# A change to a kernel

A Trainium2 kernel in raw Bass. Each change is traced through the code before it is run; then its result is given, and at the end why.

## The inputs

From the reference program:

~~~python
kernel_name = 'mk_metaformer_d1_conv_nhwc512_r4_652646'
~~~

The reference program's inputs, by name, type and shape:

~~~text
x: float32 [1, 32, 128, 128]
L0_conv_z2: float32 [1, 32, 128, 128]
L0_conv_z3: float32 [1, 32, 128, 128]
L0_conv_ln1_w: float32 [32]
L0_conv_ln1_b: float32 [32]
L0_conv_ln2_w: float32 [32]
L0_conv_ln2_b: float32 [32]
L0_conv_ln3_w: float32 [32]
L0_conv_ln3_b: float32 [32]
L0_conv_ln5_w: float32 [32]
L0_conv_ln5_b: float32 [32]
L0_conv_l1_w: float32 [32, 32]
L0_conv_l1_b: float32 [32]
L0_conv_l2_w: float32 [32, 32]
L0_conv_l2_b: float32 [32]
L0_conv_l3_w: float32 [32, 32]
L0_conv_l3_b: float32 [32]
L0_conv_l4_w: float32 [32, 32]
L0_conv_l4_b: float32 [32]
L0_conv_l5_w: float32 [32, 32]
L0_conv_l5_b: float32 [32]
L0_conv_g1_w: float32 [32, 32]
L0_conv_g1_b: float32 [32]
L0_conv_g2_w: float32 [32, 32]
L0_conv_g2_b: float32 [32]
L0_conv_g3_w: float32 [32, 32]
L0_conv_g3_b: float32 [32]
L0_conv_g4_w: float32 [32, 32]
L0_conv_g4_b: float32 [32]
L0_conv_g5_w: float32 [32, 32]
L0_conv_g5_b: float32 [32]
L0_ffn_W_g: float32 [128, 8]
L0_ffn_w1: float32 [8, 128, 512]
L0_ffn_b1: float32 [8, 512]
L0_ffn_w2: float32 [8, 512, 128]
L0_ffn_b2: float32 [8, 128]
~~~

## The kernel

This version passes the check below. Parts that the changes do not touch are left out, as marked.

~~~python
from contextlib import ExitStack
import concourse.bass as bass
from concourse import mybir
ALU = mybir.AluOpType
ACT = mybir.ActivationFunctionType
F32 = mybir.dt.float32
BF16 = mybir.dt.bfloat16
I32 = mybir.dt.int32
AX = mybir.AxisListType
P = 128
C = 32
Q = P // C
CH = P // Q
NCH = 4
SLOTS = 10
NA = 9
GROUPS = [(0, 5), (5, 7), (7, 9), (9, 10)]
E_ = 8
F = 512
K_ = F // P
TOP = 2
HALF = C + E_ - 2
TILES = 2 * HALF
RING = 8
SIDE = 8
ROW = P + SIDE
WIDE = P + ROW
RS_, BIAS_, P_LO, P_HI, TO_B, TO_OUT = range(6)
NOWHERE = 8000
EPS_C, EPS = 1e-6, 1e-5
def build(nc, x, z2, z3, conv_w, conv_b, ln_p, W_g, w1, b1, w2, b2, out):
    with ExitStack() as ctx:
        def sb(name, shape, dt=F32):
            return ctx.enter_context(nc.sbuf_tensor(name, shape, dt))
        def sem(name):
            return ctx.enter_context(nc.semaphore(name))
        bank = [ctx.enter_context(nc.psum_tensor(f"bank{i}", [P, 512], F32)) for i in range(8)]
        XR = sb("XR", [P, C, ROW])
        X = XR[:, :, SIDE:ROW]
        XRi = XR[:].rearrange("p c w -> p (c w)").bitcast(I32).rearrange("p (c w) -> p c w", c=C)
        Z23 = sb("Z23", [P, 2, C, P])
        Z2, Z3 = Z23[:, 0], Z23[:, 1]
        ZA = sb("ZA", [P, C, P])
        ZB = sb("ZB", [P, C, P])
        ZD = sb("ZD", [P, P, C])
        p2T = sb("p2T", [P, C, P])
        p3T = sb("p3T", [P, C, P])
        z12, z13 = Z2, Z3
        R = sb("R", [P, SLOTS, Q, C])
        RS = sb("RS", [P, SLOTS, Q, C])
        lnp = sb("lnp", [P, 4, 2])
        lnb = sb("lnb", [P, 96])
        braw = sb("braw", [96, C])
        BD = sb("BD", [P, NA, Q, C])
        ldif = sb("ldif", [P, 3])
        blkd = sb("blkd", [P, 3, P])
        ZDf = ZD[:].rearrange("p a b -> p (a b)")
        bsum = ZDf[0:96, 0:P]
        bhi = ZDf[0:96, 2048:2048 + P // 2].bitcast(BF16)
        bmid = ZDf[0:96, 3072:3072 + P // 2].bitcast(BF16)
        BB = sb("BB", [96, P], BF16)
        pick3 = sb("pick3", [96, P], BF16)
        ident = sb("ident", [P, P])
        blk = sb("blk", [P, P])
        cen = sb("cen", [P, P])
        sq = sb("sq", [P, 2, 512])
        sd = sb("sd", [P, 2, 512])
        rn = sb("rn", [P, 2, 512])
        sg = sb("sg", [P, 2, 256])
        epsc = sb("epsc", [P, 1])
        onec = sb("onec", [P, 1])
        bn = sb("bn", [P, C, 6])
        st = sb("st", [P, 8, C])
        mu = sb("mu", [P, P])
        var = sb("var", [P, P])
        rsd = sb("rsd", [P, P])
        sig5 = ZA[:].rearrange("p a b -> p (a b)").rearrange("p (j c) -> p j c", c=C)
        Zt = ZB[:].rearrange("p a b -> p (a b)").rearrange("p (j c) -> p j c", c=C)
        T5 = p2T
        elu_b = p3T[:].rearrange("p a b -> p (a b)")[:, 0:2048].rearrange("p (k n f) -> p k n f", k=2, n=2)
        um, ue = elu_b[:, 0], elu_b[:, 1]
        Z1_ACT = 24
        PIECES = 2
        NZ = 16
        cen_bank = [0, 1, 4, 5, 6, 7]
        proj_bank = [6, 7, 4, 5]
        BIASES = [(5, 7, 6, 0), (7, 9, 6, 256), (9, 10, 7, 0), (4, 5, 7, 128), (0, 4, 5, 0)]
        NORM = [1, 2, 3, 0, 0]
        w1s = Z2.rearrange("p c j -> p (c j)")
        w2s = Z3.rearrange("p c j -> p (c j)")
        b1r = sb("b1r", [E_ * K_, P])
        b1T = sb("b1T", [P, E_ * K_])
        b2s = sb("b2s", [P, E_ * P])
        XT = p2T
        BH = p3T[:].rearrange("p a b -> p (a b)").bitcast(BF16)[:, 0:P * C].rearrange("p (r n) -> p r n", n=C)
        AW = sb("AW", [P, 2, HALF, C], BF16)
        count_r = ZDf.bitcast(BF16)[:, 0:P * C].rearrange("p (r n) -> p r n", n=C)
        wg = sb("wg", [P, E_])
        wg_cen = sb("wg_cen", [P, 32])
        lgT = sb("lgT", [P, 2, 4 * P])
        mean_p = sb("mean_p", [P, P])
        ZAf = ZA[:].rearrange("p a b -> p (a b)")
        rt = ZAf.rearrange("p (k n) -> p k n", k=8)
        te = ZB[:].rearrange("p a b -> p (a b)")[:, 0:TILES * E_].rearrange("p (t e) -> p t e", e=E_)
        rs_ = sb("rs_", [P, 14, C])
        pp = sb("pp", [P, 6, C])
# ... lines 107 to 134 left out
        xrows = nc.dram_tensor("xrows", (C * P + 1, ROW), F32)
        brows = nc.dram_tensor("brows", (HALF * P, WIDE), F32)
        g_in = [sem(f"g_in{i}") for i in range(RING)]
        b_in = [sem(f"b_in{i}") for i in range(RING)]
        sct = [sem(f"sct{i}") for i in range(RING)]
        s = {n: sem(n) for n in (
            "w_in xr_out tbn tst trs wg_in wg_sum wg_set xl_bias txl txlc wgz lgt lgc lgx rt_ dd ds rex es ep2 pg p_set side_set blank_set blank_out wk rank vmm aw_set ve idx_set te_set cst b1_in b1_turned b1_set count_set "
            "ftx fxn fxc fw1 fm1 fad fge fm2 fyb fy").split()}
        s |= {n: sem(n) for n in (
            "ones_set r_zero diag_in lnp_in braw_in bd_in x_in z2a_in z2b_in z3_in "
            "consts lnb_set bd_set bias_mm bsum_set b_step bb_set rs_set mh_set "
            "cenz sqz varz lnz rnz zn z_one z_plus "
            "pr2 sg2 gate2 pr3 sg3 gate3 "
            "xbn xst xrs z1 z1a z1_bias amu acen asq avar ars anorm "
            "t1 t1c t1d pra sga gata g5mm g5s tz tzc tzd ein einc "
            "t5 t5c t5d cen5 sq5 var5 ln5 rn5 norm5 pr5 u5 um5 ue5 y5 x2 out_done").split()}
        block = ctx.enter_context(nc.Block())
        x_v = x.rearrange("a c i j -> i (a c) j")
        out_rows = out.rearrange("a c i j -> (a c i) j")
        def rsqrt(act, out, v, ready, count, done, before):
            act.wait_ge(s[ready], count)
            act.activation(out, v, ACT.Ln).then_inc(s[done], 1)
            act.wait_ge(s[done], before + 1)
            act.activation(out, out, ACT.Exp, scale=-0.5).then_inc(s[done], 1)
        def z1(eng, a, b, signal):
            eng.wait_ge(s["xrs"], 2)
            for c in range(a, b):
                eng.tensor_scalar(ZA[:, c, :], X[:, c, :], st[:, 2, c:c + 1], st[:, 6, c:c + 1],
                                  ALU.subtract, ALU.mult).then_inc(s[signal], 1)
        T5_DVE = (1, 4)
        def t5_copied(eng, n):
            by_dve = sum(t <= n for t in T5_DVE)
            if n in T5_DVE:
                eng.wait_ge(s["t5d"], by_dve)
            else:
                eng.wait_ge(s["t5c"], n + 1 - by_dve)
        def elu_exp(act, n):
            act.wait_ge(s["um5"], n + 1)
            if n >= 2:
                act.wait_ge(s["y5"], n - 1)
            act.activation(ue[:, n % 2, :], um[:, n % 2, :], ACT.Exp).then_inc(s["ue5"], 1)
        def elu_add(dve, n):
            U = sig5[:, 16 * n:16 * n + 16, :].rearrange("p j c -> p (j c)")
            dve.wait_ge(s["ue5"], n + 1)
            dve.scalar_tensor_tensor(U, ue[:, n % 2, :], -1.0, U, ALU.add, ALU.max).then_inc(s["y5"], 1)
        def x_add(pool, n):
            pool.wait_ge(s["y5"], n + 1)
            xs = X[:, :, 16 * n:16 * n + 16].rearrange("p c j -> p j c")
            pool.tensor_tensor(xs, xs, sig5[:, 16 * n:16 * n + 16, :], ALU.add).then_inc(s["x2"], 1)
        def row_stats(dve, eps, tag, base):
            me, mo, ve, vo = bn[:, :, 1], bn[:, :, 4], bn[:, :, 2], bn[:, :, 5]
            dve.tensor_tensor(st[:, 0, :], me, mo, ALU.add).then_inc(s[tag], 1)
            dve.tensor_tensor(st[:, 1, :], me, mo, ALU.subtract).then_inc(s[tag], 1)
            dve.tensor_tensor(st[:, 3, :], ve, vo, ALU.add).then_inc(s[tag], 1)
            dve.wait_ge(s[tag], base + 3)
            dve.tensor_scalar(st[:, 2, :], st[:, 0, :], 0.5, None, ALU.mult)
            dve.scalar_tensor_tensor(st[:, 4, :], st[:, 1, :], 0.25, st[:, 1, :], ALU.mult, ALU.mult)\
                .then_inc(s[tag], 1)
            dve.tensor_scalar(st[:, 7, :], st[:, 3, :], 1.0 / P, eps, ALU.mult, ALU.add).then_inc(s[tag], 1)
            dve.wait_ge(s[tag], base + 5)
            dve.tensor_tensor(st[:, 5, :], st[:, 7, :], st[:, 4, :], ALU.add).then_inc(s[tag], 1)
        def past(eng, signal, n):
            if n > 0:
                eng.wait_ge(signal, n)
        def load_experts(eng, expert_of, quad):
            _, vals = nc.values_load_multi_w_load_instructions(
                tile_e[0:1, 4 * quad:4 * quad + 4], engines=(eng.engine,), min_val=0, max_val=E_ - 1,
                skip_runtime_bounds_check_because="the table's entries are a count of 0 to 8, cut at 7")
            expert_of[quad] = vals
        def tiles(eng, expert_of, *stages):
            for first in (0, HALF):
                for t in range(first - 3, first + HALF):
                    for quad in range(TILES // 4):
                        if quad not in expert_of and 4 * quad <= t + 3 < 4 * quad + 4:
                            load_experts(eng, expert_of, quad)
                    for stage, ahead in stages:
                        if first <= t + ahead < first + HALF:
                            stage(t + ahead)
        def reused(t):
            return 16 * (t // RING)
        def busy_work(pe, n):
            for _ in range(n):
                pe.matmul(bank[3][:, :], blk[:], RS[:, 0:4].rearrange("p s q c -> p (s q c)"), start=True, stop=True)
        def logits(pe, h):
            pe.wait_ge(s["txlc"], 4 * h + 4)
            for g in range(4):
                c = 16 * h + 4 * g
                mm = pe.matmul(bank[6 + h][32 * g:32 * g + 32, :], wg_cen[:],
                               XT[:, c:c + 4, :].rearrange("p c i -> p (c i)"), start=True, stop=True)
            mm.then_inc(s["lgt"], 1)
        def logits_turned(pe, h):
            pe.wait_ge(s["lgc"], h + 1)
            for v in range(4):
                mm = pe.transpose(bank[1 + h][:, v * P:(v + 1) * P], lgT[:, h, v * P:(v + 1) * P], ident[:])
            mm.then_inc(s["lgx"], 1)
        @block.sync
        def _(sp):
            for h in range(0, C, C // 2):
                for q in range(Q):
                    sp.dma_start(Z2[q * C:(q + 1) * C, h:h + C // 2, :], z2[0, :, q * C + h:q * C + h + C // 2, :])\
                        .then_inc(s["z2b_in" if h else "z2a_in"], 16)
            sp.wait_ge(s["r_zero"], 2)
            for q in range(Q):
# ... lines 238 to 247 left out
            sp.dma_start(b1r[:], b1.rearrange("e (k f) -> (e k) f", k=K_)).then_inc(s["b1_in"], 16)
            sp.dma_start(wg[:], W_g).then_inc(s["wg_in"], 16)
            sp.dma_start(b2s[:], b2.rearrange("e h -> (e h)").partition_broadcast(P)).then_inc(s["w_in"], 16)
            sp.wait_ge(s["blank_set"], 3)
            sp.dma_start(brows.ap().rearrange("(t p) w -> p t w", p=P),
                         blank[:].unsqueeze(1).to_broadcast([P, HALF, WIDE])).then_inc(s["blank_out"], 16)
            sp.dma_start(xrows.ap()[C * P:C * P + 1, :], blank[0:1, P:WIDE]).then_inc(s["blank_out"], 16)
            sp.wait_ge(s["ein"], 8)
            sp.dma_start(w1s.rearrange("p (e f) -> p e f", e=E_), w1.rearrange("e h f -> h e f")).then_inc(s["w_in"], 16)
            sp.dma_start(w2s.rearrange("p (e k h) -> p e k h", e=E_, h=P), w2.rearrange("e (k p) h -> p e k h", p=P))\
# ... lines 258 to 273 left out
        def _(pool):
# ... lines 275 to 297 left out
            pool.wait_ge(s["b_step"], 1)
            pool.tensor_tensor(bsum, bsum, bhi[:], ALU.subtract).then_inc(s["b_step"], 1)
            pool.wait_ge(s["b_step"], 2)
            pool.tensor_copy(bmid[:], bsum).then_inc(s["b_step"], 1)
            pool.wait_ge(s["b_step"], 3)
            pool.tensor_tensor(bsum, bsum, bmid[:], ALU.subtract).then_inc(s["b_step"], 1)
            pool.wait_ge(s["z_one"], 1)
            for g in range(NZ):
# ... lines 306 to 308 left out
            for k in range(NCH):
                d = slice(k * CH, (k + 1) * CH)
                pool.wait_ge(s["amu"], 2 * k + 2)
                pool.tensor_tensor(ZA[:, :, d], ZA[:, :, d], mu[:, d].unsqueeze(1).to_broadcast([P, C, CH]),
                                   ALU.subtract).then_inc(s["acen"], 1)
            pool.wait_ge(s["acen"], NCH)
            pool.wait_ge(s["ars"], 2)
# ... lines 316 to 320 left out
            for n in range(7):
                x_add(pool, n)
            pool.wait_ge(s["ein"], 8)
            pool.iota(count_r, pattern=[[1, P], [0, C]], base=0, channel_multiplier=0, **imp)\
                .then_inc(s["count_set"], 1)
# ... lines 326 to 341 left out
            def gather(t):
                if t >= RING:
                    pool.wait_ge(sct[t % RING], reused(t))
                pool.indirect_dma_start(out=ring[:, t % RING, P:WIDE], out_offset=None, in_=xrows.ap(),
                                        in_offset=bass.IndirectOffsetOnAxis(ap=idx[:, t:t + 1], axis=0))\
                    .then_inc(g_in[t % RING], 16)
            def scatter(t):
                pool.wait_ge(s["fy"], t + 1)
                if t < HALF:
                    pool.indirect_dma_start(
                        out=brows.ap(), in_=ring[:, t % RING, :], in_offset=None,
                        out_offset=bass.IndirectOffsetOnAxis(ap=ringi[:, t % RING, P + TO_B:P + TO_B + 1], axis=0),
                        bounds_check=HALF * P - 1, oob_is_err=False).then_inc(sct[t % RING], 16)
                else:
                    pool.indirect_dma_start(
                        out=out_rows, in_=ring[:, t % RING, ROW:WIDE], in_offset=None,
                        out_offset=bass.IndirectOffsetOnAxis(ap=ringi[:, t % RING, P + TO_OUT:P + TO_OUT + 1], axis=0),
                        bounds_check=C * P - 1, oob_is_err=False).then_inc(sct[t % RING], 16)
# ... lines 360 to 369 left out
        def _(pe):
            def centre(g):
                pe.wait_ge(s["z2a_in" if g < 4 else "z2b_in" if g < 8 else "z3_in"], 64)
                if g == 3:
                    pe.wait_ge(s["bsum_set"], 1)
                    pe.wait_ge(s["rs_set"], 5)
                if g >= 6:
                    pe.wait_ge(s["zn"], g - 5)
                pe.matmul(bank[cen_bank[g % 6]][:, :], cen[:], Z23[:, g // 8, 4 * (g % 8):4 * (g % 8) + 4, :]
                          .rearrange("p i j -> p (i j)"), start=True, stop=True).then_inc(s["cenz"], 1)
            pe.wait_ge(s["consts"], 1)
            centre(0)
# ... lines 382 to 385 left out
            for n, (a, b, bk, col) in enumerate(BIASES):
                rows, lhsT = (96, lnb[:]) if n == 2 else (P, blkd[:, NORM[n], :])
                pe.matmul(bank[bk][0:rows, col:col + (b - a) * P], lhsT,
                          R[:, a:b].rearrange("p s q c -> p (s q c)"), start=True, stop=True).then_inc(s["bias_mm"], 1)
            for g in range(NZ):
                if 0 < g < NZ - 2:
# ... lines 392 to 397 left out
            def proj(z, tag, a, m, before):
                if before + m >= 4:
                    pe.wait_ge(s["gate2"], min(16, before + m - 3))
                    if before + m - 3 > 16:
                        pe.wait_ge(s["gate3"], before + m - 3 - 16)
                if before + m < 4:
                    pe.wait_ge(s["zn"], (11, 12, 15, 16)[m])
                pe.wait_ge(s["z_plus"], before // 2 + m // 2 + 1)
                pe.wait_ge(s["rs_set"], 6)
                o = bank[proj_bank[m % 4]]
                for h in range(2):
                    mm = pe.matmul(o[:, 256 * h:256 * h + 256], z[:, 2 * m + h, :],
                                   RS[:, a:a + 2].rearrange("p s q c -> p (s q c)"), start=True, stop=True)
                mm.then_inc(s["pr" + tag], 1)
            for m in range(16):
                proj(Z2, "2", 5, m, 0)
            for m in range(16):
                proj(Z3, "3", 7, m, 16)
            def t1(k):
                pe.wait_ge(s["anorm"], k + 1)
                for h in range(2):
                    n = 2 * k + h
                    if n >= 2:
                        pe.wait_ge(s["t1c" if n % 2 == 0 else "t1d"], n // 2)
                    for v in range(4):
                        j0 = (4 * n + v) * 4
                        mm = pe.transpose(bank[n % 2][:, v * P:(v + 1) * P],
                                          ZD[:, j0:j0 + 4, :].rearrange("p j c -> p (j c)"), ident[:])
                    mm.then_inc(s["t1"], 1)
            for k in range(NCH):
                t1(k)
            pe.wait_ge(s["b1_in"], 16)
            pe.wait_ge(s["t1c"], 4)
            pe.transpose(bank[0][:, 0:E_ * K_], b1r[:], ident[0:E_ * K_, 0:E_ * K_]).then_inc(s["b1_turned"], 1)
            pe.wait_ge(s["wg_in"], 16)
            pe.wait_ge(s["t1d"], 4)
            pe.matmul(bank[1][:, 0:E_], mean_p[:], wg[:], start=True, stop=True).then_inc(s["wg_sum"], 1)
            for n in range(C):
                pe.wait_ge(s["t1c" if n // 4 % 2 == 0 else "t1d"], n // 8 + 1)
                if n >= 4:
                    pe.wait_ge(s["gata"], n - 3)
                else:
                    pe.wait_ge(s["gate3"], 13 + n)
                pe.wait_ge(s["rs_set"], 6)
                pe.matmul(bank[proj_bank[n % 4]][:, :], ZB[:, n, :], RS[:, 0:4].rearrange("p s q c -> p (s q c)"),
                          start=True, stop=True).then_inc(s["pra"], 1)
                g = n // 4
                if n % 4 == 0:
                    if g >= 2:
                        pe.wait_ge(s["g5s"], g - 1)
                mm = pe.matmul(bank[2 + g % 2][:, (n % 4) * P:(n % 4 + 1) * P], ZB[:, n, :],
                               RS[:, 4].rearrange("p q c -> p (q c)"), start=True, stop=True)
                if n % 4 == 3:
                    mm.then_inc(s["g5mm"], 1)
            pe.wait_ge(s["gata"], C)
            for n in range(-2, 8):
                if n < 6:
                    t = n + 2
                    if t >= 2:
                        pe.wait_ge(s["tzc" if t % 2 == 0 else "tzd"], t // 2)
                    else:
                        pe.wait_ge(s["b1_set"], 1)
                        pe.wait_ge(s["wg_set"], 1)
                    for v in range(4):
                        mm = pe.transpose(bank[t % 2][:, v * P:(v + 1) * P], z13[:, 4 * t + v, :], ident[:])
                    mm.then_inc(s["tz"], 1)
                if n >= 0:
                    pe.wait_ge(s["tzc" if n % 2 == 0 else "tzd"], n // 2 + 1)
                    if n >= 4:
                        pe.wait_ge(s["einc"], n - 3)
                    for v in range(4):
                        c = 4 * n + v
                        o = bank[4 + n % 4][:, v * P:(v + 1) * P]
                        pe.matmul(o, p2T[:, c, :], z12[:, c, :], start=True, stop=False)
                        mm = pe.matmul(o, ZDf[:, c * P:(c + 1) * P], p3T[:, c, :], start=False, stop=True)
                    mm.then_inc(s["ein"], 1)
            def t5(n):
                if n:
                    t5_copied(pe, n - 1)
                else:
                    pe.wait_ge(s["einc"], 8)
                for v in range(4):
                    mm = pe.transpose(bank[0][:, v * P:(v + 1) * P],
                                      Zt[:, 16 * n + 4 * v:16 * n + 4 * v + 4, :].rearrange("p j c -> p (j c)"),
                                      ident[:])
                mm.then_inc(s["t5"], 1)
            def centre5(n):
                t5_copied(pe, n)
                if n >= 3:
                    pe.wait_ge(s["norm5"], n - 2)
                pe.matmul(bank[1 + n % 3][:, :], cen[:], T5[:, 4 * n:4 * n + 4, :].rearrange("p a b -> p (a b)"),
                          start=True, stop=True).then_inc(s["cen5"], 1)
            def var5(n):
                pe.wait_ge(s["sq5"], n + 1)
                if n >= 2:
                    pe.wait_ge(s["ln5"], n - 1)
                pe.matmul(bank[4 + n % 2][:, :], blk[:], sq[:, n % 2, :], start=True, stop=True).then_inc(s["var5"], 1)
            def proj5(n):
                pe.wait_ge(s["norm5"], n + 1)
                if n >= 2:
                    pe.wait_ge(s["u5"], n - 1)
                o = bank[6 + n % 2]
                pe.wait_ge(s["bb_set"], 3)
                pe.matmul(o[:, :], pick3[:], BB[:, :].unsqueeze(1).to_broadcast([96, 4, P]),
                          start=True, stop=False)
                for v in range(4):
                    mm = pe.matmul(o[:, v * P:(v + 1) * P], T5[:, 4 * n + v, :], RS[:, 9].rearrange("p q c -> p (q c)"),
                                   start=False, stop=(v == 3))
                mm.then_inc(s["pr5"], 1)
            for n in range(-2, 9):
                for stage, ahead in ((t5, 2), (centre5, 1), (var5, 0), (proj5, -1)):
# ... lines 509 to 511 left out
            for n in range(8):
# ... lines 513 to 515 left out
                for v in range(4):
                    mm = pe.transpose(bank[4 + n % 2][:, v * P:(v + 1) * P], X[:, 4 * n + v, :], ident[:])
                mm.then_inc(s["txl"], 1)
                if n == 5:
                    logits(pe, 0)
# ... lines 521 to 528 left out
            for n in range(C):
# ... lines 530 to 533 left out
                mm = pe.matmul(bank[0][:, 0:2 * HALF], BH[:, :, n], AW[:, :, :, n].rearrange("p a t -> p (a t)"),
                               start=(n == 0), stop=(n == C - 1))
            mm.then_inc(s["ve"], 1)
            pe.wait_ge(s["te_set"], 4)
            expert_of = {}
            def x_turn(t):
                if t < HALF:
                    pe.wait_ge(s["fxn"], t + 1)
                else:
                    pe.wait_ge(b_in[t % RING], 16 * ((t - HALF) // RING + 1))
                past(pe, s["fxc"], t - 1)
                pe.transpose(bank[t % 2][:, 0:P], ring[:, t % RING, 0:P], ident[:]).then_inc(s["ftx"], 1)
            def up(n):
                pe.wait_ge(s["fxc"], n + 1)
                past(pe, s["fad"], n - 1)
                pe.wait_ge(s["fw1"], n + 1)
                for k in range(K_):
                    mm = pe.matmul(bank[2 + n % 2][:, k * P:(k + 1) * P], w1t[:, n % 2, k * P:(k + 1) * P],
                                   xgT[:, n % 2, :], start=True, stop=True)
                mm.then_inc(s["fm1"], 1)
            def down(n):
                e = expert_of[n // 4][n % 4]
                pe.wait_ge(s["fge"], n + 1)
                past(pe, s["fyb"], n - 1)
                for k in range(K_):
                    mm = pe.matmul(bank[6 + n % 2][:, 0:P], hg[:, n % 2, k * P:(k + 1) * P],
                                   w2s[:, bass.ds(e * F + k * P, P)], start=(k == 0), stop=(k == K_ - 1))
                mm.then_inc(s["fm2"], 1)
            tiles(pe, expert_of, (x_turn, 2), (up, 1), (down, 0))
        @block.scalar
        def _(act):
            act.preload_act_table_set("natural_log_exp_and_others")
            act.wait_ge(s["mh_set"], 7)
            def square(g):
                act.wait_ge(s["cenz"], g + 1)
                if g >= 2:
                    act.wait_ge(s["varz"], g - 1)
                act.activation(sq[:, g % 2, :], bank[cen_bank[g % 6]][:, :], ACT.Square).then_inc(s["sqz"], 1)
# ... lines 572 to 578 left out
                act.activation(sd[:, g % 2, :], bank[2 + g % 2][:, :], ACT.Ln, bias=epsc[:, 0:1])\
                    .then_inc(s["lnz"], 1)
                act.wait_ge(s["lnz"], g + 1)
                act.activation(rn[:, g % 2, :], sd[:, g % 2, :], ACT.Exp, scale=-0.5).then_inc(s["rnz"], 1)
                if g == 10:
                    rsqrt(act, st[:, 6, :], st[:, 5, :], "xst", 6, "xrs", 0)
            def sigma(tag, m, before):
                act.wait_ge(s["pr" + tag], m + 1)
                if m >= 2:
                    act.wait_ge(s["gate" + tag], m - 1)
                elif before:
                    act.wait_ge(s["gate2"], 15 + m)
                act.activation(sg[:, m % 2, :].rearrange("p (h n) -> p h n", h=2),
                               bank[proj_bank[m % 4]][:].rearrange("p (h t n) -> p h t n", h=2, t=2)[:, :, 1, :],
                               ACT.Sigmoid).then_inc(s["sg" + tag], 1)
            def t1_copy(n):
                act.wait_ge(s["t1"], n + 1)
                act.activation(ZB[:, 4 * n:4 * n + 4, :].rearrange("p a b -> p (a b)"), bank[n % 2][:, :], ACT.Copy,
                               bias=1.0)\
                    .then_inc(s["t1c"], 1)
            for m in range(16):
                sigma("2", m, 0)
                if m < (C - Z1_ACT) // 2:
                    act.wait_ge(s["z1_bias"], 1)
                    for c in range(Z1_ACT + 2 * m, Z1_ACT + 2 * m + 2):
                        act.activation(ZA[:, c, :], X[:, c, :], ACT.Identity, scale=st[:, 6, c:c + 1],
                                       bias=st[:, 4, c:c + 1]).then_inc(s["z1a"], 1)
                if m in (6, 8, 10, 12):
                    k = m // 2 - 3
                    act.wait_ge(s["acen"], k + 1)
                    act.activation(ZB[:].rearrange("p a b -> p (a b)")[:, k * CH * C:(k + 1) * CH * C],
                                   ZA[:, :, k * CH:(k + 1) * CH].rearrange("p c j -> p j c"), ACT.Square)\
                        .then_inc(s["asq"], 1)
            for m in range(16):
                sigma("3", m, 16)
                if m == 0:
                    act.preload_act_table_set("natural_log_exp_and_others")
                    rsqrt(act, rsd[:], var[:], "avar", 8, "ars", 0)
            for n in range(0, 8, 2):
                t1_copy(n)
            act.wait_ge(s["b1_turned"], 1)
            act.activation(b1T[:], bank[0][:, 0:E_ * K_], ACT.Copy).then_inc(s["b1_set"], 1)
            for n in range(C):
                act.wait_ge(s["pra"], n + 1)
                if n >= 2:
                    act.wait_ge(s["gata"], n - 1)
                else:
                    act.wait_ge(s["gate3"], 15 + n)
                act.activation(sg[:, n % 2, :].rearrange("p (h n) -> p h n", h=2),
                               bank[proj_bank[n % 4]][:].rearrange("p (h t n) -> p h t n", h=2, t=2)[:, :, 1, :],
                               ACT.Sigmoid).then_inc(s["sga"], 1)
                if n % 4 == 3:
                    g = n // 4
                    act.wait_ge(s["g5mm"], g + 1)
                    act.activation(sig5[:, 16 * g:16 * g + 16, :].rearrange("p j c -> p (j c)"),
                                   bank[2 + g % 2][:, :], ACT.Sigmoid).then_inc(s["g5s"], 1)
            def tz_copy(n):
                act.wait_ge(s["tz"], n + 1)
                act.activation(ZDf[:, 512 * n:512 * n + 512], bank[n % 2][:, :], ACT.Copy).then_inc(s["tzc"], 1)
            def z_copy(n):
                act.wait_ge(s["ein"], n + 1)
                act.activation(Zt[:, :, 4 * n:4 * n + 4].rearrange("p j c -> p c j"),
                               bank[4 + n % 4][:, :].rearrange("p (c j) -> p c j", c=4), ACT.Copy).then_inc(s["einc"], 1)
            for n in range(-2, 8):
                if n < 6 and n % 2 == 0:
                    tz_copy(n + 2)
                if n >= 0:
                    z_copy(n)
            def t5_copy(n):
                if n in T5_DVE:
                    return
                act.wait_ge(s["t5"], n + 1)
                act.activation(T5[:, 4 * n:4 * n + 4, :].rearrange("p a b -> p (a b)"), bank[0][:, :],
                               ACT.Copy).then_inc(s["t5c"], 1)
            def square5(n):
                act.wait_ge(s["cen5"], n + 1)
                if n >= 2:
                    act.wait_ge(s["var5"], n - 1)
                act.activation(sq[:, n % 2, :], bank[1 + n % 3][:, :], ACT.Square).then_inc(s["sq5"], 1)
            def rsqrt5(n):
                act.wait_ge(s["var5"], n + 1)
                if n >= 2:
                    act.wait_ge(s["norm5"], n - 1)
                act.activation(sd[:, n % 2, :], bank[4 + n % 2][:, :], ACT.Ln, bias=epsc[:, 0:1]).then_inc(s["ln5"], 1)
                act.wait_ge(s["ln5"], n + 1)
                act.activation(rn[:, n % 2, :], sd[:, n % 2, :], ACT.Exp, scale=-0.5).then_inc(s["rn5"], 1)
# ... lines 665 to 671 left out
            def logits_copy(h):
                act.wait_ge(s["lgt"], h + 1)
                act.activation(lgT[:, h, :], bank[6 + h][:, :], ACT.Copy).then_inc(s["lgc"], 1)
# ... lines 675 to 695 left out
            def gelu(n):
                act.wait_ge(s["fad"], n + 1)
                past(act, s["fm2"], n - 1)
                act.activation(hg[:, n % 2, :], hs[:, n % 2, :], ACT.Gelu).then_inc(s["fge"], 1)
            def w1_copy(n):
                e = expert_of[n // 4][n % 4]
                past(act, s["fm1"], n - 1)
                act.activation(w1t[:, n % 2, :], w1s[:, bass.ds(e * F, F)], ACT.Copy).then_inc(s["fw1"], 1)
            def x_normed(t):
                if t < HALF:
                    x = ring[:, t % RING, :]
                    act.wait_ge(g_in[t % RING], 16 * (t // RING + 1))
                    act.activation(x[:, 0:P], x[:, ROW:WIDE], ACT.Identity, scale=x[:, P + RS_:P + RS_ + 1],
                                   bias=x[:, P + BIAS_:P + BIAS_ + 1]).then_inc(s["fxn"], 1)
            tiles(act, expert_of, (w1_copy, 2), (x_normed, 3), (gelu, 1))
        @block.vector
        def _(dve):
            dve.memset(R[:], 0.0).then_inc(s["r_zero"], 1)
            dve.memset(wg_cen[:], 0.0).then_inc(s["wgz"], 1)
            dve.memset(BD[:], 0.0).then_inc(s["r_zero"], 1)
            dve.memset(pick3[:], 0.0).then_inc(s["mh_set"], 1)
# ... lines 717 to 729 left out
            dve.wait_ge(s["mh_set"], 10 + Q)
            dve.tensor_tensor(cen[:], ident[:], blk[:], ALU.subtract).then_inc(s["consts"], 1)
            dve.wait_ge(s["lnp_in"], 64)
            dve.tensor_copy(lnb[:], lnp[:, 3, 1:2].to_broadcast([P, 96])).then_inc(s["lnb_set"], 1)
            dve.tensor_tensor(ldif[:], lnp[:, 0:3, 1], lnp[:, 0:3, 0], ALU.subtract).then_inc(s["bd_set"], 1)
            dve.wait_ge(s["bd_set"], 1)
            for g in range(3):
                dve.tensor_scalar(blkd[:, g, :], blk[:], ldif[:, g:g + 1], None, ALU.mult).then_inc(s["lnb_set"], 1)
            dve.wait_ge(s["diag_in"], 64)
            dve.tensor_scalar(RS[:, NA], R[:, NA], lnp[:, 3, 0:1], None, ALU.mult).then_inc(s["rs_set"], 1)
            dve.wait_ge(s["braw_in"], 16)
            for n, (a, b, bk, col) in enumerate(BIASES):
                dve.wait_ge(s["bias_mm"], (2, 2, 4, 4, 5)[n])
                prod = bank[bk][0:96 if n == 2 else P, col:col + (b - a) * P]
                if n == 2:
                    dve.tensor_tensor(bsum.rearrange("p (q c) -> p q c", c=C), prod.rearrange("p (q c) -> p q c", c=C),
                                      braw[:].unsqueeze(1).to_broadcast([96, Q, C]), ALU.add).then_inc(s["bsum_set"], 1)
                else:
                    dve.scalar_tensor_tensor(RS[:, a:b], R[:, a:b], lnp[:, NORM[n], 0:1],
                                             prod.rearrange("p (s q c) -> p s q c", q=Q, c=C), ALU.mult, ALU.add)\
                        .then_inc(s["rs_set"], 1)
            for g in range(NZ):
                dve.wait_ge(s["rnz"], g + 1)
                dve.tensor_tensor(Z23[:, g // 8, 4 * (g % 8):4 * (g % 8) + 4, :].rearrange("p i j -> p (i j)"),
                                  bank[cen_bank[g % 6]][:, :], rn[:, g % 2, :], ALU.mult).then_inc(s["zn"], 1)
                if 2 <= g < 10:
# ... lines 756 to 768 left out
                if g == 10:
                    dve.wait_ge(s["bd_in"], 64)
                    dve.wait_ge(s["rs_set"], 5)
                    dve.scalar_tensor_tensor(RS[:, 0:NA], BD[:], 1.0 / C, RS[:, 0:NA], ALU.mult, ALU.add)\
                        .then_inc(s["rs_set"], 1)
                if g == 11:
                    dve.wait_ge(s["mh_set"], 7)
                    dve.wait_ge(s["b_step"], 4)
                    dve.tensor_copy(BB[0:1, :], bhi[0:1, :]).then_inc(s["bb_set"], 1)
                    dve.tensor_copy(BB[32:33, :], bmid[32:33, :]).then_inc(s["bb_set"], 1)
                    dve.tensor_copy(BB[64:65, :], bsum[64:65, :]).then_inc(s["bb_set"], 1)
            def gate(dst, tag, m):
                dve.wait_ge(s["sg" + tag], m + 1)
                dve.tensor_tensor(
                    dst[:].rearrange("p c (q i) -> p i q c", q=Q)[:, 2 * m:2 * m + 2],
                    bank[proj_bank[m % 4]][:, :].rearrange("p (h t q c) -> p h t q c", h=2, t=2, q=Q)[:, :, 0],
                    sg[:, m % 2, :].rearrange("p (h q c) -> p h q c", h=2, q=Q), ALU.mult)\
                    .then_inc(s["gate" + tag], 1)
            for m in range(16):
                gate(p2T, "2", m)
                if m < 2:
                    z1(dve, 16 + m * (Z1_ACT - 16) // 2, 16 + (m + 1) * (Z1_ACT - 16) // 2, "z1")
                if m in (2, 4, 6, 8):
                    k = m // 2 - 1
                    d = slice(k * CH, (k + 1) * CH)
                    dve.wait_ge(s["z1"], Z1_ACT)
                    dve.wait_ge(s["z1a"], C - Z1_ACT)
                    dve.tensor_reduce(mu[:, d], ZA[:, :, d].rearrange("p c j -> p j c"), AX.X, ALU.add)\
                        .then_inc(s["amu"], 1)
                    dve.wait_ge(s["amu"], 2 * k + 1)
                    dve.tensor_scalar(mu[:, d], mu[:, d], 1.0 / C, None, ALU.mult).then_inc(s["amu"], 1)
                if m in (9, 11, 13, 15):
                    k = (m - 9) // 2
                    d = slice(k * CH, (k + 1) * CH)
                    dve.wait_ge(s["asq"], k + 1)
                    dve.tensor_reduce(var[:, d], ZB[:].rearrange("p a b -> p (a b)")[:, k * CH * C:(k + 1) * CH * C]
                                      .rearrange("p (j c) -> p j c", c=C), AX.X, ALU.add).then_inc(s["avar"], 1)
                    dve.wait_ge(s["avar"], 2 * k + 1)
                    dve.tensor_scalar(var[:, d], var[:, d], 1.0 / C, EPS, ALU.mult, ALU.add).then_inc(s["avar"], 1)
            for m in range(16):
                gate(p3T, "3", m)
            for n in range(1, 8, 2):
                dve.wait_ge(s["t1"], n + 1)
                dve.tensor_scalar(ZB[:, 4 * n:4 * n + 4, :].rearrange("p a b -> p (a b)"), bank[1][:, :], 1.0, None, ALU.add)\
                    .then_inc(s["t1d"], 1)
            for n in range(C):
                if n == 2:
                    dve.wait_ge(s["wg_sum"], 1)
                    dve.wait_ge(s["wgz"], 1)
                    dve.tensor_tensor(wg_cen[:, 0:E_], wg[:], bank[1][:, 0:E_], ALU.subtract).then_inc(s["wg_set"], 1)
                dve.wait_ge(s["sga"], n + 1)
                dve.tensor_tensor(
                    Z23[:, :, :, 4 * n:4 * n + 4].rearrange("p h c j -> p h j c"),
                    bank[proj_bank[n % 4]][:, :].rearrange("p (h t j c) -> p h t j c", h=2, t=2, c=C)[:, :, 0],
                    sg[:, n % 2, :].rearrange("p (h j c) -> p h j c", h=2, c=C), ALU.mult).then_inc(s["gata"], 1)
            for n in range(1, 8, 2):
                dve.wait_ge(s["tz"], n + 1)
                dve.tensor_copy(ZDf[:, 512 * n:512 * n + 512], bank[1][:, :]).then_inc(s["tzd"], 1)
            def norm5(n):
                dve.wait_ge(s["rn5"], n + 1)
                dve.tensor_tensor(T5[:, 4 * n:4 * n + 4, :].rearrange("p a b -> p (a b)"), bank[1 + n % 3][:, :],
                                  rn[:, n % 2, :], ALU.mult).then_inc(s["norm5"], 1)
            def elu_u(n):
                dve.wait_ge(s["pr5"], n + 1)
                if n >= 2:
                    dve.wait_ge(s["ue5"], n - 1)
                dve.wait_ge(s["g5s"], 8)
                U = sig5[:, 16 * n:16 * n + 16, :].rearrange("p j c -> p (j c)")
                dve.tensor_tensor(U, bank[6 + n % 2][:, :], U, ALU.mult).then_inc(s["u5"], 1)
                dve.wait_ge(s["u5"], n + 1)
                dve.tensor_scalar(um[:, n % 2, :], U, 0.0, None, ALU.min).then_inc(s["um5"], 1)
            for n in range(-1, 10):
                if n + 2 in T5_DVE:
                    dve.wait_ge(s["t5"], n + 3)
                    dve.tensor_copy(T5[:, 4 * (n + 2):4 * (n + 3), :].rearrange("p a b -> p (a b)"), bank[0][:, :])\
                        .then_inc(s["t5d"], 1)
                if 0 <= n < 8:
                    norm5(n)
                if 0 <= n - 1 < 8:
# ... lines 848 to 860 left out
            def step(ins):
                ins.then_inc(s["rt_"], 1)
                done[0] += 1
                dve.wait_ge(s["rt_"], done[0])
            def ce(k):
                return rt[:, k, 0:C * E_].rearrange("p (c e) -> p c e", e=E_)
            def over_e(v):
                return v.unsqueeze(2).to_broadcast([P, C, E_])
            def over_c(v):
                return v.unsqueeze(1).to_broadcast([P, C, E_])
            def kec(k):
                return rt[:, k, :].rearrange("p (k e c) -> p k e c", k=TOP, e=E_)
            dve.wait_ge(s["cst"], 8)
            dve.wait_ge(s["lgx"], 2)
            D, m1 = ce(0), rs_[:, 0, :]
            for h in range(2):
                L = bank[1 + h][:, :].rearrange("p (v g e) -> p g v e", v=4, g=4)[:, :, :, 0:E_]
                m1h = m1[:, 16 * h:16 * h + 16].rearrange("p (g v) -> p g v", g=4)
                step(dve.tensor_reduce(m1h, L, AX.X, ALU.max))
                dve.tensor_tensor(D[:, 16 * h:16 * h + 16, :].rearrange("p (g v) e -> p g v e", g=4), L,
                                  m1h.unsqueeze(3).to_broadcast([P, 4, 4, E_]), ALU.subtract).then_inc(s["dd"], 1)
            dve.wait_ge(s["dd"], 2)
            r1, m2, r2, R2 = rs_[:, 1, :], rs_[:, 2, :], rs_[:, 3, :], rs_[:, 4:6, :]
# ... lines 884 to 904 left out
            dve.tensor_tensor(cnt[:].rearrange("p (k e) -> p k e", k=TOP), re_[:, 0], hot[:, :, :, 0], ALU.add)\
                .then_inc(s["wk"], 1)
            dve.tensor_tensor(rt[:, 7, :], rt[:, 4, :], rt[:, 3, :], ALU.subtract).then_inc(s["rt_"], 1)
            done[0] += 1
            p1, p2, first_lo, first_hi = rs_[:, 8, :], rs_[:, 9, :], rs_[:, 10, :], rs_[:, 11, :]
# ... lines 910 to 948 left out
            def same(out, what, count, n):
                return dve.tensor_tensor(out, what.unsqueeze(1).to_broadcast([P, count, n]),
                                         count_r[:, 0:count, 0:n], ALU.is_equal)
# ... lines 952 to 979 left out
            def x_copy(n):
                dve.wait_ge(s["ftx"], n + 1)
                past(dve, s["fm1"], n - 1)
                dve.tensor_copy(xgT[:, n % 2, :], bank[n % 2][:, 0:P]).then_inc(s["fxc"], 1)
            def add_b1(n):
                e = expert_of[n // 4][n % 4]
                dve.wait_ge(s["fm1"], n + 1)
                past(dve, s["fge"], n - 1)
                dve.tensor_tensor(hs[:, n % 2, :].rearrange("p (k t) -> p k t", k=K_),
                                  bank[2 + n % 2][:, :].rearrange("p (k t) -> p k t", k=K_),
                                  b1T[:, bass.ds(e * K_, K_)].unsqueeze(2).to_broadcast([P, K_, P]), ALU.add)\
                    .then_inc(s["fad"], 1)
            def add_b2(n):
                e = expert_of[n // 4][n % 4]
                dve.wait_ge(s["fm2"], n + 1)
                past(dve, s["fy"], n - 1)
                dve.tensor_tensor(yb[:, n % 2, :], bank[6 + n % 2][:, 0:P], b2s[:, bass.ds(e * P, P)], ALU.add)\
                    .then_inc(s["fyb"], 1)
                x = ring[:, n % RING, :]
                p = P + (P_LO if n < HALF else P_HI)
                dve.wait_ge(s["fyb"], n + 1)
                dve.scalar_tensor_tensor(x[:, ROW:WIDE], yb[:, n % 2, :], x[:, p:p + 1], x[:, ROW:WIDE],
                                         ALU.mult, ALU.add).then_inc(s["fy"], 1)
            tiles(dve, expert_of, (x_copy, 2), (add_b1, 1), (add_b2, 0))
def kernel(**inputs):
    import numpy as np
    import concourse.bacc as _bacc
    from concourse.bass_utils import run_bass_kernel_spmd as _run
    c = {k[8:]: np.asarray(v) for k, v in inputs.items() if k.startswith("L0_conv_")}
    names = ["l1", "g1", "l2", "g2", "g5", "l3", "g3", "l4", "g4", "l5"]
    arrays = {
        "x": np.asarray(inputs["x"]), "z2": c["z2"], "z3": c["z3"],
        "conv_w": np.stack([c[n + "_w"] for n in names], axis=1),
        "conv_b": np.stack([c[n + "_b"] for n in names]),
        "ln_p": np.stack([np.stack([c[f"ln{i}_w"], c[f"ln{i}_b"]], axis=1) for i in (1, 2, 3, 5)], axis=1),
    }
    for n in ("W_g", "w1", "b1", "w2", "b2"):
        arrays[n] = np.asarray(inputs["L0_ffn_" + n])
    nc = _bacc.Bacc("TRN2", target_bir_lowering=False, num_devices=1)
    feeds, args = {}, []
    for name, a in arrays.items():
        a = np.ascontiguousarray(a)
        feeds[f"in_{name}"] = a
        args.append(nc.dram_tensor(f"in_{name}", a.shape, mybir.dt.from_np(a.dtype), kind="ExternalInput").ap())
    args.append(nc.dram_tensor("out", (1, C, P, P), F32, kind="ExternalOutput").ap())
    build(nc, *args)
    r = _run(nc, [feeds], core_ids=[0])
    return r.results[0]["out"]
~~~

## The check

Each version is built for the chip and then run in the instruction-level simulator with its race detector on. The run must end, and the outputs must be finite and agree with the reference within bounds. A version can fail by a data race, a semaphore race, a deadlock, NaN or inf, wrong values, a read of memory that it has not written, or a refusal by the build. The simulator fills memory that was never written with NaN and refuses most reads of bytes that still belong to an earlier tile.

## Change 1, to the kernel above

~~~diff
--- before.py
+++ after.py
@@ -12,6 +12,7 @@
 Q = P // C
 CH = P // Q
 NCH = 4
+AHEAD = 512
 SLOTS = 10
 NA = 9
 GROUPS = [(0, 5), (5, 7), (7, 9), (9, 10)]
@@ -34,13 +35,15 @@
             return ctx.enter_context(nc.sbuf_tensor(name, shape, dt))
         def sem(name):
             return ctx.enter_context(nc.semaphore(name))
-        bank = [ctx.enter_context(nc.psum_tensor(f"bank{i}", [P, 512], F32)) for i in range(8)]
+        banks = ctx.enter_context(nc.psum_tensor("bank", [P, 8 * 512], F32))
+        bank = [banks[:, 512 * i:512 * i + 512] for i in range(8)]
         XR = sb("XR", [P, C, ROW])
         X = XR[:, :, SIDE:ROW]
         XRi = XR[:].rearrange("p c w -> p (c w)").bitcast(I32).rearrange("p (c w) -> p c w", c=C)
         Z23 = sb("Z23", [P, 2, C, P])
         Z2, Z3 = Z23[:, 0], Z23[:, 1]
-        ZA = sb("ZA", [P, C, P])
+        ZAw = sb("ZA", [P, C * P + 3 * AHEAD - P])
+        ZA = ZAw[:, 0:C * P].rearrange("p (c j) -> p c j", c=C)
         ZB = sb("ZB", [P, C, P])
         ZD = sb("ZD", [P, P, C])
         p2T = sb("p2T", [P, C, P])
@@ -82,6 +85,7 @@
         Z1_ACT = 24
         PIECES = 2
         NZ = 16
+        pair_bank = [2, 6, 4, 0]
         cen_bank = [0, 1, 4, 5, 6, 7]
         proj_bank = [6, 7, 4, 5]
         BIASES = [(5, 7, 6, 0), (7, 9, 6, 256), (9, 10, 7, 0), (4, 5, 7, 128), (0, 4, 5, 0)]
@@ -146,7 +150,7 @@
             "cenz sqz varz lnz rnz zn z_one z_plus "
             "pr2 sg2 gate2 pr3 sg3 gate3 "
             "xbn xst xrs z1 z1a z1_bias amu acen asq avar ars anorm "
-            "t1 t1c t1d pra sga gata g5mm g5s tz tzc tzd ein einc "
+            "t1 t1c t1d pra sga gata tz tzc tzd ein einc "
             "t5 t5c t5d cen5 sq5 var5 ln5 rn5 norm5 pr5 u5 um5 ue5 y5 x2 out_done").split()}
         block = ctx.enter_context(nc.Block())
         x_v = x.rearrange("a c i j -> i (a c) j")
@@ -215,6 +219,14 @@
         def busy_work(pe, n):
             for _ in range(n):
                 pe.matmul(bank[3][:, :], blk[:], RS[:, 0:4].rearrange("p s q c -> p (s q c)"), start=True, stop=True)
+        def pair(n):
+            at = 512 * pair_bank[n % 4]
+            return banks[:, at:at + 1024].rearrange("p (j w) -> p j w", j=4)[:, :, 0:5 * C]\
+                .rearrange("p j (s c) -> p s j c", s=5)
+        def gates(n, a, b):
+            at = n * P
+            return ZAw[:, at:at + 3 * AHEAD].rearrange("p (s w) -> p s w", s=3)[:, a:b, 0:P]\
+                .rearrange("p s (j c) -> p s j c", c=C)
         def logits(pe, h):
             pe.wait_ge(s["txlc"], 4 * h + 4)
             for g in range(4):
@@ -436,19 +448,22 @@
                 pe.wait_ge(s["t1c" if n // 4 % 2 == 0 else "t1d"], n // 8 + 1)
                 if n >= 4:
                     pe.wait_ge(s["gata"], n - 3)
-                else:
-                    pe.wait_ge(s["gate3"], 13 + n)
+                elif n == 1:
+                    pe.wait_ge(s["gate3"], 14)
+                elif n == 2:
+                    pe.wait_ge(s["gate3"], 16)
+                elif n == 3:
+                    pe.wait_ge(s["t1c"], 4)
+                    pe.wait_ge(s["t1d"], 4)
+                    pe.wait_ge(s["b1_set"], 1)
+                    pe.wait_ge(s["wg_set"], 1)
                 pe.wait_ge(s["rs_set"], 6)
-                pe.matmul(bank[proj_bank[n % 4]][:, :], ZB[:, n, :], RS[:, 0:4].rearrange("p s q c -> p (s q c)"),
-                          start=True, stop=True).then_inc(s["pra"], 1)
-                g = n // 4
-                if n % 4 == 0:
-                    if g >= 2:
-                        pe.wait_ge(s["g5s"], g - 1)
-                mm = pe.matmul(bank[2 + g % 2][:, (n % 4) * P:(n % 4 + 1) * P], ZB[:, n, :],
-                               RS[:, 4].rearrange("p q c -> p (q c)"), start=True, stop=True)
-                if n % 4 == 3:
-                    mm.then_inc(s["g5mm"], 1)
+                for g in range(2):
+                    d = slice(64 * g, 64 * g + 64)
+                    mm = pe.matmul(bank[pair_bank[n % 4] + g].rearrange("p (q w) -> p q w", q=2)[:, :, 0:5 * C],
+                                   ZB[d, n, :], RS[d, 0:5, 2 * g:2 * g + 2, :].rearrange("p s q c -> p q s c"),
+                                   start=True, stop=True)
+                mm.then_inc(s["pra"], 1)
             pe.wait_ge(s["gata"], C)
             for n in range(-2, 8):
                 if n < 6:
@@ -620,18 +635,9 @@
             act.activation(b1T[:], bank[0][:, 0:E_ * K_], ACT.Copy).then_inc(s["b1_set"], 1)
             for n in range(C):
                 act.wait_ge(s["pra"], n + 1)
-                if n >= 2:
-                    act.wait_ge(s["gata"], n - 1)
-                else:
-                    act.wait_ge(s["gate3"], 15 + n)
-                act.activation(sg[:, n % 2, :].rearrange("p (h n) -> p h n", h=2),
-                               bank[proj_bank[n % 4]][:].rearrange("p (h t n) -> p h t n", h=2, t=2)[:, :, 1, :],
-                               ACT.Sigmoid).then_inc(s["sga"], 1)
-                if n % 4 == 3:
-                    g = n // 4
-                    act.wait_ge(s["g5mm"], g + 1)
-                    act.activation(sig5[:, 16 * g:16 * g + 16, :].rearrange("p j c -> p (j c)"),
-                                   bank[2 + g % 2][:, :], ACT.Sigmoid).then_inc(s["g5s"], 1)
+                if n >= 4:
+                    act.wait_ge(s["gata"], n - 3)
+                act.activation(gates(n, 0, 3), pair(n)[:, 2:5], ACT.Sigmoid).then_inc(s["sga"], 1)
             def tz_copy(n):
                 act.wait_ge(s["tz"], n + 1)
                 act.activation(ZDf[:, 512 * n:512 * n + 512], bank[n % 2][:, :], ACT.Copy).then_inc(s["tzc"], 1)
@@ -811,16 +817,13 @@
                 dve.wait_ge(s["t1"], n + 1)
                 dve.tensor_scalar(ZB[:, 4 * n:4 * n + 4, :].rearrange("p a b -> p (a b)"), bank[1][:, :], 1.0, None, ALU.add)\
                     .then_inc(s["t1d"], 1)
+            dve.wait_ge(s["wg_sum"], 1)
+            dve.wait_ge(s["wgz"], 1)
+            dve.tensor_tensor(wg_cen[:, 0:E_], wg[:], bank[1][:, 0:E_], ALU.subtract).then_inc(s["wg_set"], 1)
             for n in range(C):
-                if n == 2:
-                    dve.wait_ge(s["wg_sum"], 1)
-                    dve.wait_ge(s["wgz"], 1)
-                    dve.tensor_tensor(wg_cen[:, 0:E_], wg[:], bank[1][:, 0:E_], ALU.subtract).then_inc(s["wg_set"], 1)
                 dve.wait_ge(s["sga"], n + 1)
-                dve.tensor_tensor(
-                    Z23[:, :, :, 4 * n:4 * n + 4].rearrange("p h c j -> p h j c"),
-                    bank[proj_bank[n % 4]][:, :].rearrange("p (h t j c) -> p h t j c", h=2, t=2, c=C)[:, :, 0],
-                    sg[:, n % 2, :].rearrange("p (h j c) -> p h j c", h=2, c=C), ALU.mult).then_inc(s["gata"], 1)
+                dve.tensor_tensor(Z23[:, :, :, 4 * n:4 * n + 4].rearrange("p h c j -> p h j c"),
+                                  pair(n)[:, 0:2], gates(n, 1, 3), ALU.mult).then_inc(s["gata"], 1)
             for n in range(1, 8, 2):
                 dve.wait_ge(s["tz"], n + 1)
                 dve.tensor_copy(ZDf[:, 512 * n:512 * n + 512], bank[1][:, :]).then_inc(s["tzd"], 1)
@@ -832,7 +835,7 @@
                 dve.wait_ge(s["pr5"], n + 1)
                 if n >= 2:
                     dve.wait_ge(s["ue5"], n - 1)
-                dve.wait_ge(s["g5s"], 8)
+                dve.wait_ge(s["sga"], C)
                 U = sig5[:, 16 * n:16 * n + 16, :].rearrange("p j c -> p (j c)")
                 dve.tensor_tensor(U, bank[6 + n % 2][:, :], U, ALU.mult).then_inc(s["u5"], 1)
                 dve.wait_ge(s["u5"], n + 1)
@@ -1006,7 +1009,7 @@
     import concourse.bacc as _bacc
     from concourse.bass_utils import run_bass_kernel_spmd as _run
     c = {k[8:]: np.asarray(v) for k, v in inputs.items() if k.startswith("L0_conv_")}
-    names = ["l1", "g1", "l2", "g2", "g5", "l3", "g3", "l4", "g4", "l5"]
+    names = ["l1", "l2", "g5", "g1", "g2", "l3", "g3", "l4", "g4", "l5"]
     arrays = {
         "x": np.asarray(inputs["x"]), "z2": c["z2"], "z3": c["z3"],
         "conv_w": np.stack([c[n + "_w"] for n in names], axis=1),
~~~

### Trace

1. The diff, hunk by hunk.
- `AHEAD = 512` is new.
- Eight PSUM tensors become one `banks` [128, 4096], with `bank[i]` a 512-column slice.
- `ZA` becomes a view of `ZAw` [128, 4096 + 1536 - 128 = 5504].
- `pair_bank = [2, 6, 4, 0]` is added. Semaphores `g5mm` and `g5s` are dropped. Helpers `pair` and `gates` are added.
- PE loop over C: two matmuls of K=64 into two banks replace one K=128 matmul plus the g5 matmul. The waits change.
- ACT loop: one Sigmoid over three gates writes into `ZAw`.
- DVE: the `wg_set` work moves ahead of the loop, and the multiply reads `pair` and `gates`.
- `elu_u` waits on `sga` ≥ C.
- The order of `names` becomes l1, l2, g5, g1, g2.

2. PSUM naming. `bank[i]` covers columns 512i to 512i+511, 2048 bytes, so it is exactly bank i. Old uses such as `bank[6 + h][32 * g:32 * g + 32, :]` index an access pattern in the same way. All eight banks were already taken, so the total is still 16 KiB. No bytes move.

3. `ZA` views. `ZA` covers elements 0 to 4095 as (c j). `sig5`, `ZAf` and `rt` merge contiguous dimensions, as `w1s` already does on the view `Z2`. Their row step is now 5504 elements, which only affects dim 0.

4. SBUF space. Growth is 1408 × 4 = 5632 bytes per partition. The printed `sb` calls sum to about 185.7 kB before the change (XR 17408, Z23 32768, ZA/ZB/ZD 49152, p2T/p3T 32768, R/RS 10240, sq/sd/rn 12288, and smaller ones), so about 191.3 kB after. The Trainium skill's SBUF page gives about 208 KiB usable, 212992 bytes. That leaves about 21.6 kB for `ring`, `w1t`, `hs`, `hg`, `xgT`, `yb`, `blank` and others. Their declarations are in lines left out, and whether they are allocations or views is not visible. The total cannot be formed, so this stays a residual risk.

5. Slot order. Do slots 0 to 4 share one normalisation? `BIASES` entries (4,5) and (0,4) have `NORM[3] = NORM[4] = 0`, so every one of the five uses ln1. `conv_w` and `conv_b` both follow `names`, so weights and biases are permuted together. Slots 5 to 9 are unchanged.

6. Is dropping half of K valid? `R` is zeroed and receives diagonal blocks. `blkd` is `blk` times a per-row scalar, so its product stays block diagonal, and `BD` is zeroed and filled with four DMAs in the same way. Output columns q=0,1 therefore take only partitions 0–63, and q=2,3 only 64–127. With g=0 the operands are `ZB[0:64, n, :]` and `RS[0:64, 0:5, 0:2, :]`; with g=1 they are 64:128 and q 2:4. The sums keep every nonzero term. The block-fill lines are partly left out, but the earlier `RS[:, 5:7]` projections rely on the same shape.

7. Matmul legality. The moving operand is [64, 2, 5, 32] = 320 columns, and the output is [128, 2, 160] = 320 elements, inside one bank (256 + 160 = 416 ≤ 512). The differing dimension split also occurs in `proj5` (`[96, 4, P]` into `o[:, :]`). Start partitions 0 and 64 are legal row positions.

8. Row tiles and banks. Different row tiles of one tiling mode must not write one bank and quadrant at the same time. For n=0, g=0 writes bank 2 and g=1 writes bank 3; n=1 uses 6 and 7; n=2 uses 4 and 5; n=3 uses 0 and 1; n=4 returns to 2 and 3. Even banks get only rows 0–63 and odd banks only rows 64–127. Reuse is four trips later behind `gata`. The increment sits on the second matmul only; the skill's TensorE page states that matmuls complete in program order even when packed, so `pra` covers both.

9. First trips against earlier bank users.
- n=0, banks 2 and 3: the last readers were the `lnz` activations of `sd`. `proj` waited for `zn` ≥ 16, which follows `rnz` and `lnz` 16. Removing the old `gate3` ≥ 13 wait costs nothing here.
- n=1, banks 6 and 7: last read by gate3 m=12 and m=13; `gate3` ≥ 14 covers both.
- n=2, banks 4 and 5: m=14 and m=15; `gate3` ≥ 16.
- n=3, banks 0 and 1: `t1c` ≥ 4, `t1d` ≥ 4, `b1_set` (ACT's read of bank 0) and `wg_set` (DVE's read of bank 1).
- n=4: `gata` ≥ 1. n=17: `gata` ≥ 14, trip 13 finished. n=31: `gata` ≥ 28, trip 27 finished.

10. Could n=3 deadlock? ACT issues `b1_set` before its loop, after `b1_turned`, which PE issues before its loop. DVE issues `wg_set` before its loop, needing `wg_sum`, also issued before PE's loop and needing `wg_in` and `t1d` 4. DVE did `t1d` just before. No wait points forward.

11. Shapes of the readers. `pair(n)` takes 1024 columns as 4 × 256, keeps 160, and gives (s, j, c) = (5, 4, 32). Matmul column q·256 + s·32 + c matches j=q. `[:, 2:5]` is g5, g1, g2; `[:, 0:2]` is l1, l2. `gates(n, 1, 3)` is g1, g2 with shape (2, 4, 32), and the output `Z23[..., 4n:4n+4]` is (2, 4, 32). So h=0 gets l1·g1 and h=1 gets l2·g2, as before. DVE has one PSUM input. The skill's advanced page allows one instruction to read several banks.

12. `gates` layout. Trip n writes 128-element blocks n (g5), n+4 (g1) and n+8 (g2). n=31: start 3968, slice end 5504, equal to `ZAw`'s width. Block n is `sig5[:, 4n:4n+4, :]`. Does another trip spoil it? Trips n-4 and n-8 write block n earlier; none later does. The final value is g5.

13. Does ACT overwrite a gate still being read? Trip 4 writes blocks 4, 8 and 12; blocks 4 and 8 hold trip 0's g1 and g2. ACT waits for `gata` ≥ 1, which DVE sets on finishing trip 0. Trip 20 waits for 17, trip 16 finished. Trips 0 to 3 write blocks 0–11 without mutual overlap.

14. Trip 0 now writes `ZA` earlier than the old n=3. Does Pool still read the normalised input? PE ran `t1(3)`, which waits for `anorm` ≥ 4, before its first `pra`; ACT waits for `pra` ≥ 1. The `anorm` producer is in left-out lines, but its count of four is consumed here. The extra columns are fully written before being read.

15. Removed waits. ACT's `gate3` ≥ 15+n protected `sg`, no longer written in this loop. `g5s` ≥ 8 in `elu_u` becomes `sga` ≥ 32, covering all g5 writes. DVE for trip n waits for `sga` ≥ n+1, so ACT and DVE never read the same pair together; ACT on n+1 is in other banks. Later tz and einsum work waits for `gata` ≥ C.

16. Weighing. No ordering, value or bounds fault appears. The riskiest access is the staggered gate write over `ZAw`, closed by `act.wait_ge(s["gata"], n - 3)`. The unformed SBUF total is what could still produce a build refusal. The forecast is a pass.

Verdict before the run: it passes the check (chance of passing: 84 in 100).

### Result

The version passed the check. It also gave the right result on a Trainium2 chip.

## Why change 1 passed

A near version failed with a data race:

~~~text
PsumBankConflict: PSUM bank conflict (core 0): DVE READ(bank) and the earlier Activation READ(bank) both use PSUM bank 4, partitions 0-31, and nothing orders them: the earlier instruction is Activation instruction #104 and engine DVE is only synchronized with Activation instructions through #102.
Prior Instruction I-5249 : ACT Activation out=[dt.float32@ZA_set:[[4096, 128], [32, 4], [128, 2], [1, 32]]] in=[dt.float32@bank_set+2176:[[4096, 128], [512, 4], [160, 2], [1, 32]], 0, 1, 0] func=ActivationFunctionType.Sigmoid  update:S[g5s]++1
[cut]
~~~

From that version to this one (the hunks that bear on the fault; 8 others are left out):

~~~diff
--- before.py
+++ after.py
@@ -84,4 +86,5 @@
         PIECES = 2
         NZ = 16
+        pair_bank = [2, 6, 4, 0]
         cen_bank = [0, 1, 4, 5, 6, 7]
         proj_bank = [6, 7, 4, 5]
@@ -217,10 +220,12 @@
             for _ in range(n):
                 pe.matmul(bank[3][:, :], blk[:], RS[:, 0:4].rearrange("p s q c -> p (s q c)"), start=True, stop=True)
-        def four(m):
-            at = 2048 * (1 - m % 2)
-            return banks[:, at:at + 2048].rearrange("p (q w) -> p q w", q=Q)[:, :, 0:320]\
-                .rearrange("p q (k s c) -> p q k s c", k=2, s=5)
-        def sga(n):
-            return sg[:].rearrange("p m (k q h c) -> p (m k) q h c", k=2, q=Q, h=2)[:, n % 4]
+        def pair(n):
+            at = 512 * pair_bank[n % 4]
+            return banks[:, at:at + 1024].rearrange("p (j w) -> p j w", j=4)[:, :, 0:5 * C]\
+                .rearrange("p j (s c) -> p s j c", s=5)
+        def gates(n, a, b):
+            at = n * P
+            return ZAw[:, at:at + 3 * AHEAD].rearrange("p (s w) -> p s w", s=3)[:, a:b, 0:P]\
+                .rearrange("p s (j c) -> p s j c", c=C)
         def logits(pe, h):
             pe.wait_ge(s["txlc"], 4 * h + 4)
@@ -440,25 +445,25 @@
             pe.wait_ge(s["t1d"], 4)
             pe.matmul(bank[1][:, 0:E_], mean_p[:], wg[:], start=True, stop=True).then_inc(s["wg_sum"], 1)
-            for m in range(C // 2):
-                pe.wait_ge(s["t1c" if m // 2 % 2 == 0 else "t1d"], m // 4 + 1)
-                if m >= 2:
-                    pe.wait_ge(s["gata"], 2 * m - 2)
-                    pe.wait_ge(s["g5s"], m - 1)
-                elif m == 1:
+            for n in range(C):
+                pe.wait_ge(s["t1c" if n // 4 % 2 == 0 else "t1d"], n // 8 + 1)
+                if n >= 4:
+                    pe.wait_ge(s["gata"], n - 3)
+                elif n == 1:
+                    pe.wait_ge(s["gate3"], 14)
+                elif n == 2:
+                    pe.wait_ge(s["gate3"], 16)
+                elif n == 3:
                     pe.wait_ge(s["t1c"], 4)
                     pe.wait_ge(s["t1d"], 4)
                     pe.wait_ge(s["b1_set"], 1)
                     pe.wait_ge(s["wg_set"], 1)
-                else:
-                    pe.wait_ge(s["gate3"], 16)
                 pe.wait_ge(s["rs_set"], 6)
-                for k in range(2):
-                    for q in range(Q):
-                        d = slice(q * C, (q + 1) * C)
-                        mm = pe.matmul(bank[4 * (1 - m % 2) + q][:, 160 * k:160 * k + 160], ZB[d, 2 * m + k, :],
-                                       RS[d, 0:5, q, :], start=True, stop=True)
+                for g in range(2):
+                    d = slice(64 * g, 64 * g + 64)
+                    mm = pe.matmul(bank[pair_bank[n % 4] + g].rearrange("p (q w) -> p q w", q=2)[:, :, 0:5 * C],
+                                   ZB[d, n, :], RS[d, 0:5, 2 * g:2 * g + 2, :].rearrange("p s q c -> p q s c"),
+                                   start=True, stop=True)
                 mm.then_inc(s["pra"], 1)
             pe.wait_ge(s["gata"], C)
-            pe.wait_ge(s["g5s"], C // 2)
             for n in range(-2, 8):
                 if n < 6:
@@ -629,15 +634,9 @@
             act.wait_ge(s["b1_turned"], 1)
             act.activation(b1T[:], bank[0][:, 0:E_ * K_], ACT.Copy).then_inc(s["b1_set"], 1)
-            for m in range(C // 2):
-                act.wait_ge(s["pra"], m + 1)
-                for k in range(2):
-                    n = 2 * m + k
-                    if n >= 4:
-                        act.wait_ge(s["gata"], n - 3)
-                    else:
-                        act.wait_ge(s["gate3"], 16)
-                    act.activation(sga(n), four(m)[:, :, k, 1:4:2, :], ACT.Sigmoid).then_inc(s["sga"], 1)
-                act.activation(sig5[:, 8 * m:8 * m + 8, :].rearrange("p (k q) c -> p q k c", k=2),
-                               four(m)[:, :, :, 4, :], ACT.Sigmoid).then_inc(s["g5s"], 1)
+            for n in range(C):
+                act.wait_ge(s["pra"], n + 1)
+                if n >= 4:
+                    act.wait_ge(s["gata"], n - 3)
+                act.activation(gates(n, 0, 3), pair(n)[:, 2:5], ACT.Sigmoid).then_inc(s["sga"], 1)
             def tz_copy(n):
                 act.wait_ge(s["tz"], n + 1)
@@ -824,6 +823,6 @@
             for n in range(C):
                 dve.wait_ge(s["sga"], n + 1)
-                dve.tensor_tensor(Z23[:, :, :, 4 * n:4 * n + 4].rearrange("p h c j -> p j h c"),
-                                  four(n // 2)[:, :, n % 2, 0:4:2, :], sga(n), ALU.mult).then_inc(s["gata"], 1)
+                dve.tensor_tensor(Z23[:, :, :, 4 * n:4 * n + 4].rearrange("p h c j -> p h j c"),
+                                  pair(n)[:, 0:2], gates(n, 1, 3), ALU.mult).then_inc(s["gata"], 1)
             for n in range(1, 8, 2):
                 dve.wait_ge(s["tz"], n + 1)
~~~

The place most likely to break is the PSUM banks that ACT and DVE share, which now hold g5 as well as g1 and g2. The deciding rule, from the Trainium skill's PSUM page and the message, is that two engines may not access one bank and quadrant at once, reads included.

The near version read the g5 gate in a later instruction that signalled `g5s`, while DVE waited only on `sga`. The blamed Sigmoid starts at element 2176 = 2048 + 128 of the banks and writes `ZA` from offset 0. That is `four(0)[:, :, :, 4, :]`, over banks 4 to 7. DVE was synchronized through #102 and the g5 read is #104, so the DVE party is likely its n=0 multiply, after `sga` ≥ 1.

Here `act.activation(gates(n, 0, 3), pair(n)[:, 2:5], ACT.Sigmoid).then_inc(s["sga"], 1)` is ACT's only read of that pair in trip n, and `dve.wait_ge(s["sga"], n + 1)` follows its completion. ACT's next trip on the same banks, n+4, waits for `gata` ≥ n+1. Trips n+1 to n+3 use the other pairs of `pair_bank = [2, 6, 4, 0]`. In the version before the change, g5 had banks 2 and 3, which that loop's multiply never read.

The trace in hindsight. The forecast was right. Step 15 decided it: DVE waits for `sga` ≥ n+1, and ACT's following trips use other banks; steps 9 and 13 supply the `gata` waits. Step 16 named the gate write over `ZAw` as the riskiest access, whereas the near failure lay in the shared bank reads that step 15 closed. The recounts hold: 5504 columns, 5632 bytes of growth, about 185.7 kB of printed allocations before and 191.3 kB after. The pass settles the open space total of step 4, the block fill of step 6 and the `anorm` producer of step 14, all of which rested partly on left-out lines. The chip run gave the right result too.

To carry over. When several results of one matmul group share a PSUM bank between ACT and DVE, check that the semaphore DVE waits on covers ACT's last read of that bank, and that ACT's next use of it waits for DVE. Disjoint columns do not help.
